# A change to a kernel

A Trainium2 kernel in Tile. Each change is traced through the code before it is run; then its result is given, and at the end why.

## The inputs

From the reference program:

~~~python
kernel_name = 'mk_gnn_resnorm_d1_gnn_r8_dc64ba'
_drawn_inputs = setup_inputs
def setup_inputs(seed: int=0):
    np.random.seed(seed)
    _w = jnp.asarray
    def _rec_inputs():
        import jax
        import jax.numpy as jnp
        _gk = jax.random.key(seed)
        x = -0.001812 + 1 * jax.random.normal(jax.random.fold_in(_gk, 1), (12500, 32), jnp.float32)
        _s = jax.random.randint(jax.random.fold_in(_gk, 2), (200000,), 0, 12500, jnp.int32)
        _d = jax.random.randint(jax.random.fold_in(_gk, 3), (200000,), 0, 12500, jnp.int32)
        _loop = jnp.arange(12500, dtype=jnp.int32)
        src = jnp.concatenate([_s, _d, _loop])
        dst = jnp.concatenate([_d, _s, _loop])
        _o = jnp.argsort(dst, stable=True)
        src = src[_o]
        dst = dst[_o]
        edge_attr_10 = jax.random.uniform(jax.random.fold_in(_gk, 12), (412500, 10), jnp.float32, 0.0, 0.999998)
        edge_attr_3 = 0.00158508 + 0.999651 * jax.random.normal(jax.random.fold_in(_gk, 13), (412500, 3), jnp.float32)
        edge_weight = jax.random.uniform(jax.random.fold_in(_gk, 14), (412500,), jnp.float32, 0.0, 0.999997)
        return (x, src, dst, edge_attr_10, edge_attr_3, edge_weight)
    x, src, dst, edge_attr_10, edge_attr_3, edge_weight = _rec_inputs()
    def _L0_gnn_setup():
        import jax, jax.numpy as jnp
        import numpy as np
        SQRT3 = 3.0 ** 0.5
        def _mlp(emb, w1, w2):
            h = jax.nn.relu(emb @ w1 / jnp.sqrt(jnp.float32(w1.shape[0])))
            return h @ w2 / jnp.sqrt(jnp.float32(w2.shape[0]))
        key = jax.random.key(seed)
        ks = jax.random.split(key, 10)
        N, E = (1250, 20000)
        x = jax.random.normal(ks[0], (N, 32), jnp.float32)
        edge_src = jax.random.randint(ks[1], (E,), 0, N)
        edge_dst = jax.random.randint(ks[2], (E,), 0, N)
        edge_vec = jax.random.normal(ks[3], (E, 3), jnp.float32)
        emb = jax.random.uniform(ks[4], (E, 10), jnp.float32)
        norm = jax.random.uniform(ks[5], (E,), jnp.float32)
        fc1_w1 = jax.random.normal(ks[6], (10, 16), jnp.float32)
        fc1_w2 = jax.random.normal(ks[7], (16, 512), jnp.float32)
        fc2_w1 = jax.random.normal(ks[8], (10, 16), jnp.float32)
        fc2_w2 = jax.random.normal(ks[9], (16, 384), jnp.float32)
        return dict(x=x, edge_src=edge_src, edge_dst=edge_dst, edge_vec=edge_vec, emb=emb, norm=norm, num_nodes=N, fc1_w1=fc1_w1, fc1_w2=fc1_w2, fc2_w1=fc2_w1, fc2_w2=fc2_w2)
    _L0_gnn_all = _L0_gnn_setup()
    _L0_gnn_in = {k: v for k, v in _L0_gnn_all.items() if k in ('fc1_w1', 'fc1_w2', 'fc2_w1', 'fc2_w2')}
    del _L0_gnn_all
    return {'x': x, 'src': src, 'dst': dst, 'edge_attr_10': edge_attr_10, 'edge_attr_3': edge_attr_3, 'edge_weight': edge_weight, 'L0_gnn_fc1_w1': _L0_gnn_in['fc1_w1'], 'L0_gnn_fc1_w2': _L0_gnn_in['fc1_w2'], 'L0_gnn_fc2_w1': _L0_gnn_in['fc2_w1'], 'L0_gnn_fc2_w2': _L0_gnn_in['fc2_w2']}
def setup_inputs(seed=0):
    import zlib
    import numpy as np
    out = dict(_drawn_inputs(seed))
    spreads = {}
    factors = {}
    for name, (base, spread) in spreads.items():
        noise = np.random.default_rng([zlib.crc32(name.encode()), seed]).standard_normal(out[name].shape)
        drawn = base * np.exp(spread * noise) if base else spread * noise
        out[name] = jnp.asarray(drawn.astype(out[name].dtype))
    for name, factor in factors.items():
        out[name] = (out[name] * factor).astype(out[name].dtype)
    return out
~~~

## The kernel

This version passes the check below.

~~~python
from contextlib import ExitStack
from types import SimpleNamespace
import concourse.bass as bass
import concourse.tile as tile
from concourse import mybir
from concourse.masks import make_identity
from concourse._compat import with_exitstack
F32 = mybir.dt.float32
BF16 = mybir.dt.bfloat16
I32 = mybir.dt.int32
AF = mybir.ActivationFunctionType
OP = mybir.AluOpType
AX = mybir.AxisListType
PSUM = bass.MemoryType.PSUM
DRAM = bass.MemoryType.DRAM
P = 128
NJ = 4
NT = 4
BE = P * NT
GE = NJ * BE
C = NJ * NT
WIN = P // NJ
CH = 8
SQRT3 = 3.0**0.5
EPS = 1e-5
@with_exitstack
def gnn(ctx, tc, a, acc):
    nc = tc.nc
    N, D = a["x"].shape
    NG = a["src"].shape[1] // C
    H = 16
    nt, nv, ns, ng, sy = nc.tensor, nc.vector, nc.scalar, nc.gpsimd, nc.sync
    const = ctx.enter_context(tc.tile_pool(name="const", bufs=1))
    dram = ctx.enter_context(tc.tile_pool(name="dram", bufs=1, space=DRAM))
    ident = const.tile([P, P], F32, name="ident")
    make_identity(nc, ident)
    negI = const.tile([P, P], BF16, name="negI")
    nv.tensor_scalar_mul(negI, ident, -1.0)
    r1 = const.tile([P, 4, 4, 8], F32, name="r1")
    nv.memset(r1, 0.0)
    for k in range(4):
        nv.tensor_reduce(r1[:, k, k, :], ident.rearrange("p (h w) -> p w h", w=8), AX.X, OP.add)
    jk = const.tile([P, NJ, 4], F32, name="jk")
    nv.tensor_reduce(jk, ident.rearrange("p (j k u) -> p j k u", j=NJ, k=4), AX.X, OP.add)
    jm = const.tile([P, NJ], F32, name="jm")
    nv.tensor_reduce(jm, jk, AX.X, OP.add)
    r2 = const.tile([P, 2, 2, 2, NJ, 4], F32, name="r2")
    nv.memset(r2, 0.0)
    for w in range(2):
        nv.tensor_add(r2[:, 0, w, w, :, 0], jk[:, :, 0], jk[:, :, 1])
        nv.tensor_copy(r2[:, 0, w, w, :, 1], jk[:, :, 2])
        nv.tensor_copy(r2[:, 0, w, w, :, 2], jk[:, :, 3])
        nv.tensor_add(r2[:, 1, w, w, :, 0], jk[:, :, 0], jk[:, :, 1])
        nv.tensor_add(r2[:, 1, w, w, :, 1], jk[:, :, 2], jk[:, :, 3])
    perm = const.tile([P, NJ, 2, 2, 8], F32, name="perm")
    for q in range(2):
        nv.tensor_copy(perm[:, :, q], ident.rearrange("p (j q k u) -> p j q k u", j=NJ, q=2, k=2)[:, :, 0])
    iota_i = const.tile([P, P], I32, name="iota_i")
    ng.iota(iota_i, pattern=[[1, P]], base=0, channel_multiplier=0)
    iota = const.tile([P, P], F32, name="iota")
    nv.tensor_copy(iota, iota_i)
    lane_i = const.tile([P, 1], I32, name="lane_i")
    ng.iota(lane_i, pattern=[[0, 1]], base=0, channel_multiplier=1)
    lane = const.tile([P, 1], F32, name="lane")
    nv.tensor_copy(lane, lane_i)
    nlane = const.tile([P, 1], F32, name="nlane")
    nv.tensor_copy(nlane, lane)
    for j in range(1, NJ):
        nv.scalar_tensor_tensor(nlane, jm[:, j:j + 1], -float(WIN * j), nlane, op0=OP.mult, op1=OP.add)
    lower = const.tile([P, P], F32, name="lower")
    ng.memset(lower, 1.0)
    ng.affine_select(lower, lower, pattern=[[-1, P]], compare_op=OP.is_ge, fill=0.0, base=0, channel_multiplier=1)
    spare = const.tile([P, 1], F32, name="spare")
    nv.tensor_scalar(spare, lane, float(N), None, op0=OP.add)
    w1bd = const.tile([NJ * 10, 2, H, NJ], F32, name="w1bd")
    wt = const.tile([96, 4, P], BF16, name="wt")
    wl = const.tile([P, 8, 2, 4, 8], BF16, name="wl")
    idx_g = const.tile([P, NG], I32, name="idx_g")
    idx_s = const.tile([P, NG], I32, name="idx_s")
    nw0 = const.tile([P, NG], F32, name="nw0")
    nwoff = const.tile([P, NG], F32, name="nwoff")
    d0 = const.tile([P, NG, NJ], F32, name="d0")
    stray = const.tile([1, 1], I32, name="stray")
    sy.dma_start(acc[0:N, :], a["x"])
    with tc.tile_pool(name="pre", bufs=1) as pre:
        zero = pre.tile([P, D], F32, name="zero")
        nv.memset(zero, 0.0)
        sy.dma_start(acc[N:N + P, :], zero)
        nv.memset(w1bd, 0.0)
        w1t = pre.tile([NJ * 10, 2, H], F32, name="w1t")
        for j in range(NJ):
            for l, w in enumerate((a["fc1_w1"], a["fc2_w1"])):
                sy.dma_start(w1t[j * 10:(j + 1) * 10, l, :], w)
        nv.tensor_scalar_mul(w1t, w1t, 1.0 / 10.0**0.5)
        jten = pre.tile([NJ * 10, NJ], F32, name="jten")
        nv.tensor_reduce(jten, ident[:NJ * 10, :NJ * 10].rearrange("p (j e) -> p j e", e=10), AX.X, OP.add)
        for j in range(NJ):
            nv.tensor_mul(w1bd[:, :, :, j], w1t, jten[:, j:j + 1, None].to_broadcast([NJ * 10, 2, H]))
        def parts(dst, w, shape, tag):
            d = pre.tile(shape, F32, name=f"d{tag}")
            nv.tensor_copy(dst[:, 0], w)
            nv.tensor_sub(d, w, dst[:, 0])
            nv.tensor_copy(dst[:, 1], d)
            nv.tensor_sub(d, d, dst[:, 1])
            nv.tensor_copy(dst[:, 2], d)
        a1 = 1.0 / 32.0**0.5
        wa = pre.tile([16, 4, H, 8], F32, name="wa")
        for ty in range(4):
            sy.dma_start(wa[:, ty], a["fc1_w2"][:, ty * 128:(ty + 1) * 128].rearrange("h (u w) -> u h w", w=8))
        nv.tensor_scalar_mul(wa, wa, 0.25 * a1)
        nv.tensor_scalar_mul(wa[:, 2], wa[:, 2], SQRT3)
        wap = pre.tile([16, 3, 4, P], BF16, name="wap")
        parts(wap, wa.rearrange("u t h w -> u t (h w)"), [16, 4, P], "a")
        was = dram.tile([4, 16, 3, P], BF16, name="was")
        for ty in range(4):
            sy.dma_start(was[ty], wap[:, :, ty, :])
        for ty in range(4):
            b = 0
            for n in (3, 2, 1):
                sy.dma_start(wt[b:b + 16 * n, ty, :], was[ty, :, 0:n, :])
                b += 16 * n
        wb = pre.tile([H, 6, 8, 8], F32, name="wb")
        sy.dma_start(wb.rearrange("h t u w -> h (t u w)"), a["fc2_w2"])
        nv.tensor_scalar_mul(wb, wb, 0.25 * 0.25)
        nv.tensor_scalar_mul(wb[:, 4], wb[:, 4], SQRT3)
        wr = pre.tile([H, 8, 2, 4, 8], F32, name="wr")
        for q, kinds in enumerate(((0, 1, 5, 5), (2, 3, 4, 5))):
            for k, ty in enumerate(kinds):
                nv.tensor_copy(wr[:, :, q, k, :], wb[:, ty].rearrange("h u w -> h w u"))
        wbp = pre.tile([H, 3, 512], BF16, name="wbp")
        parts(wbp, wr.rearrange("h w q k u -> h (w q k u)"), [H, 512], "b")
        wbs = dram.tile([H, 3, 512], BF16, name="wbs")
        sy.dma_start(wbs, wbp)
        b = 0
        wlf = wl.rearrange("p w q k u -> p (w q k u)")
        for n in (3, 3, 2):
            sy.dma_start(wlf[b:b + 16 * n, :], wbs[:, 0:n, :])
            b += 16 * n
        w0 = pre.tile([P, NG], F32, name="w0")
        woff = pre.tile([P, NG], F32, name="woff")
        drow = pre.tile([P, NG, NT, NJ], I32, name="drow")
        sy.dma_start(drow.rearrange("p g t j -> p (g t j)"), a["dst"][0:1, :].to_broadcast([P, NG * C]))
        nv.tensor_copy(d0, drow[:, :, 0, :])
        nv.tensor_scalar_mul(w0, d0[:, :, 0], jm[:, 0:1])
        for j in range(1, NJ):
            nv.scalar_tensor_tensor(w0, d0[:, :, j], jm[:, j:j + 1], w0, op0=OP.mult, op1=OP.add)
        nv.tensor_scalar(w0, w0, nlane, None, op0=OP.add)
        nv.tensor_sub(woff, w0, d0[:, :, 0])
        nv.tensor_scalar_mul(nw0, w0, -1.0)
        nv.tensor_scalar_mul(nwoff, woff, -1.0)
        nv.tensor_scalar(idx_g, w0, float(N - 1), None, op0=OP.min)
        nv.tensor_scalar(idx_s, d0[:, :, 0], lane, None, op0=OP.add)
        dall = pre.tile([P, NG, NT, NJ], I32, name="dall")
        sy.dma_start(dall.rearrange("p g t j -> p (g t j)"), a["dst"])
        dlf = pre.tile([P, NG, NT, NJ], F32, name="dlf")
        nv.tensor_copy(dlf, dall)
        nv.tensor_sub(dlf, dlf, d0[:, :, None, :].to_broadcast([P, NG, NT, NJ]))
        lim = pre.tile([P, 4], F32, name="lim")
        nv.tensor_reduce(lim[:, 0:1], dlf.rearrange("p g t j -> p (g t j)"), AX.X, OP.max)
        nv.tensor_reduce(lim[:, 1:2], woff, AX.X, OP.max)
        nv.tensor_reduce(lim[:, 2:3], dlf.rearrange("p g t j -> p (g t j)"), AX.X, OP.min)
        nv.tensor_reduce(lim[:, 3:4], woff, AX.X, OP.min)
        nv.tensor_scalar(lim[:, 0:1], lim[:, 0:1], WIN - 0.5, None, op0=OP.is_gt)
        nv.tensor_scalar(lim[:, 1:2], lim[:, 1:2], P - 0.5, None, op0=OP.is_gt)
        nv.tensor_scalar(lim[:, 2:4], lim[:, 2:4], -0.5, None, op0=OP.is_lt)
        one = pre.tile([P, 1], F32, name="one")
        nv.memset(one, 1.0)
        with tc.tile_pool(name="pre_ps", bufs=1, space=PSUM) as pps:
            pl = pps.tile([1, 4], F32, name="pl")
            nt.matmul(pl, one, lim, start=True, stop=True)
            out_of = pre.tile([1, 1], F32, name="out_of")
            nv.tensor_reduce(out_of, pl, AX.X, OP.add)
            nv.tensor_copy(stray, out_of)
    def stages(w, ps, dr):
        def chunk(q, n, g0):
            c = n * C
            tb = w.tile([P, CH, 7 * C], F32, name="tb", bufs=2)
            si = w.tile([P, CH * C], I32, name="si", bufs=2)
            v = w.tile([P, 3, CH * C], F32, name="v", bufs=1)
            sq = w.tile([P, 3, CH * C], F32, name="sq", bufs=1)
            n2 = w.tile([P, CH * C], F32, name="n2", bufs=1)
            y = w.tile([P, CH * C], F32, name="y", bufs=1)
            z = w.tile([P, CH * C], F32, name="z", bufs=1)
            q["tb"], q["si"] = tb, si
            n2, y, z = n2[:, :c], y[:, :c], z[:, :c]
            r = tb[:, :n, 0:48].rearrange("p g (k c) -> p k g c", k=3)
            rz = tb[:, :n, 32:48]
            sg = tb[:, :n, 80:96]
            def by_group(x):
                return x.rearrange("p (g c) -> p g c", c=C)
            sy.dma_start(v[:, :, :c], a["vec"][:, :, bass.ds(g0 * C, c)])
            sy.dma_start(tb[:, :n, 96:112], by_group(a["weight"][:, bass.ds(g0 * C, c)]))
            sy.dma_start(si[:, :c], a["src"][:, bass.ds(g0 * C, c)])
            yield
            ns.activation(sq[:, :, :c], v[:, :, :c], AF.Square)
            yield
            ng.tensor_add(n2, sq[:, 0, :c], sq[:, 1, :c])
            yield
            ng.tensor_add(n2, n2, sq[:, 2, :c])
            yield
            ns.activation(z, n2, AF.Sqrt)
            yield
            nv.reciprocal(y, z)
            yield
            ng.tensor_mul(z, n2, y)
            yield
            ng.tensor_mul(z, z, y)
            yield
            nv.tensor_scalar(z, z, -0.5, 1.5, op0=OP.mult, op1=OP.add)
            yield
            ng.tensor_mul(y, y, z)
            yield
            ng.tensor_mul(r, v[:, :, :c].rearrange("p k (g c) -> p k g c", c=C),
                          by_group(y)[:, None].to_broadcast([P, 3, n, C]))
            yield
            nv.tensor_scalar(sg, rz, 0.0, 2.0, op0=OP.is_ge, op1=OP.mult)
            nv.tensor_scalar(sg, sg, -1.0, None, op0=OP.add)
            yield
            ng.tensor_mul(by_group(z), sg, rz)
            yield
            nv.tensor_scalar(z, z, 1.0, None, op0=OP.add)
            nv.reciprocal(y, z)
            yield
            ng.tensor_mul(tb[:, :n, 48:80].rearrange("p g (k c) -> p k g c", k=2), r[:, 0:2],
                          by_group(y)[:, None].to_broadcast([P, 2, n, C]))
        def views(t):
            tb = t["q"]["tb"][:, t["i"], :]
            t["r"] = tb[:, 0:48].rearrange("p (k c) -> p k c", k=3)
            t["p"] = tb[:, 48:80].rearrange("p (k c) -> p k c", k=2)
            t["s"] = tb[:, 80:96]
            t["n"] = tb[:, 96:112]
        def start(t):
            g = t["g"]
            t["xg"] = w.tile([P, C, 2, D], F32, name="xg", bufs=2)
            xw = t["xw"] = w.tile([P, D], F32, name="xw", bufs=3)
            ng.indirect_dma_start(out=xw, out_offset=None, in_=a["x"],
                                  in_offset=bass.IndirectOffsetOnAxis(ap=idx_g[:, g:g + 1], axis=0))
        def gather(t, c):
            i = t["i"] * C + c
            ng.indirect_dma_start(out=t["xg"][:, c, 0, :], out_offset=None, in_=a["x"],
                                  in_offset=bass.IndirectOffsetOnAxis(ap=t["q"]["si"][:, i:i + 1], axis=0))
        def load(t):
            g = t["g"]
            em = t["em"] = w.tile([NJ * 10, BE], F32, name="em", bufs=2)
            sy.dma_start(em, a["emb"][g])
            dt = t["dt"] = w.tile([P, BE], I32, name="dt", bufs=2)
            for j in range(NJ):
                sy.dma_start(dt[j * WIN:(j + 1) * WIN, :], a["dst_t"][g, j:j + 1, :].to_broadcast([WIN, BE]))
        def is_zero(x, y, bias):
            ns.activation(x, y, AF.Abs, bias=bias)
            ns.activation(x, x, AF.Relu, bias=1.0, scale=-1.0)
        def onehot(t):
            g = t["g"]
            oh = t["oh"] = w.tile([P, BE], F32, name="oh", bufs=1)
            is_zero(oh, t["dt"], nw0[:, g:g + 1])
            bd = t["bd"] = w.tile([P, NJ, D], F32, name="bd", bufs=1)
            ng.tensor_mul(bd, t["xw"][:, None, :].to_broadcast([P, NJ, D]), jm[:, :, None].to_broadcast([P, NJ, D]))
        def dest(t):
            px = ps.tile([P, NT, NJ * D], F32, name="px", tag="misc", bufs=2)
            for k in range(NT):
                nt.matmul(px[:, k, :], t["oh"][:, k * P:(k + 1) * P], t["bd"].rearrange("p j d -> p (j d)"), start=True, stop=True)
            ns.activation(t["xg"][:, :, 1, :], px.rearrange("p t (j d) -> p (t j) d", j=NJ), AF.Copy)
        def places(t):
            po = ps.tile([P, NT, P], F32, name="pt", tag="misc", bufs=2)
            for k in range(NT):
                nt.matmul(po[:, k, :], t["oh"][:, k * P:(k + 1) * P], ident, is_transpose=True, start=(k == 0), stop=True,
                          skip_group_check=True)
            oe = t["oe"] = w.tile([P, C, WIN], F32, name="oe", bufs=6)
            ns.activation(oe.rearrange("p c n -> p (c n)"), po.rearrange("p t q -> p (t q)"), AF.Copy)
        def rotate(t, n):
            xg = t["xg"]
            xt = xg.rearrange("p (t j) s d -> p t j s d", t=NT)
            if n == 0:
                t["fe"] = w.tile([P, NT, 4, 2, 8, NJ], F32, name="fe", bufs=2)
                t["m"] = w.tile([P, 3, C * 2, 8], F32, name="m", bufs=1)
            fe, m = t["fe"], t["m"]
            def kind(k):
                return fe[:, :, k].rearrange("p t s u j -> p t j s u")
            al = kind(1).rearrange("p t j s u -> p t j (s u)")
            dd = m[:, 0]
            ddt = dd.rearrange("p (t j s) u -> p t j (s u)", t=NT, s=2)
            ddc = dd.rearrange("p (c s) u -> p c (s u)", s=2)
            pd = m[:, 1:3].rearrange("p k (c s) u -> p k c (s u)", s=2)
            if n == 0:
                ns.activation(kind(0), xt[:, :, :, :, 0:8], AF.Copy)
                for s in range(2):
                    nv.tensor_mul(m.rearrange("p k (c s) u -> p k c s u", s=2)[:, :, :, s],
                                  xg[:, :, s, 8:32].rearrange("p c (k u) -> p k c u", k=3),
                                  t["r"][:, :, :, None].to_broadcast([P, 3, C, 8]))
            elif n == 1:
                nv.tensor_add(m[:, 0], m[:, 0], m[:, 1])
            elif n == 2:
                nv.tensor_add(al, ddt, m[:, 2].rearrange("p (t j s) u -> p t j (s u)", t=NT, s=2))
            elif n == 3:
                nv.tensor_mul(dd.rearrange("p (c s) u -> p c s u", s=2), xg[:, :, :, 24:32],
                              t["s"][:, :, None, None].to_broadcast([P, C, 2, 8]))
            elif n == 4:
                nv.tensor_add(ddt, ddt, al)
            elif n == 5:
                nv.tensor_mul(pd, ddc[:, None].to_broadcast([P, 2, C, 16]), t["p"][:, :, :, None].to_broadcast([P, 2, C, 16]))
            else:
                k = n - 6
                nv.tensor_sub(kind(2 + k), xt[:, :, :, :, 8 + 8 * k:16 + 8 * k],
                              m[:, 1 + k].rearrange("p (t j s) u -> p t j s u", t=NT, s=2))
        def split(pt, f3, lo, k, func=AF.Copy, scale=1.0):
            if k:
                nt.matmul(pt[lo:, :], negI[lo:, lo:], f3[lo:, k - 1, :], start=False, stop=True, skip_group_check=True)
            if func == AF.Copy:
                ns.activation(f3[lo:, k, :], pt[lo:, :], AF.Copy)
            else:
                ns.activation(f3[lo:, k, :], pt[lo:, :], func, scale=scale if k < 2 else 1.0)
        def feat(t, kp, k):
            fe = t["fe"]
            if k == 0:
                t["pf"] = pf = ps.tile([P, BE], F32, name="pf", tag="misc", bufs=2)
                for i in range(NT):
                    src = fe[:, i, 2 * kp:2 * kp + 2].rearrange("p k s u j -> p (k s u j)")
                    nt.matmul(pf[:, i * P:(i + 1) * P], src, ident, is_transpose=True, start=(i == 0), stop=True, skip_group_check=True)
                t["f3"] = w.tile([P, 3, BE], BF16, name="f3", bufs=2)
            split(t["pf"], t["f3"], 0, k)
            if k == 2:
                sc = t["sc", kp] = dr.tile([3, P, BE], BF16, name=f"sc{kp}")
                sy.dma_start(sc.rearrange("a l n -> l a n"), t["f3"])
        def stack(t, kd):
            sc = t["sc", kd // 2]
            k = kd % 2
            st = t["st", kd] = w.tile([96, NJ, BE], BF16, name=f"st{kd}", bufs=2)
            b = 0
            for part, rep in enumerate((3, 2, 1)):
                src = sc[part, k * 64:(k + 1) * 64, :].rearrange("(i j) n -> i (j n)", j=NJ)
                sy.dma_start(st[b:b + 16 * rep].rearrange("p j n -> p (j n)"), src[:, None, :].to_broadcast([16, rep, NJ * BE]))
                b += 16 * rep
        def hidden(t, k):
            if k == 0:
                ph = t["ph"] = ps.tile([P, BE], F32, name="ph", tag="misc", bufs=2)
                nt.matmul(ph, w1bd.rearrange("p l h j -> p (l h j)"), t["em"], start=True, stop=True)
                t["h3"] = w.tile([P, 3, BE], BF16, name="h3", bufs=1)
            split(t["ph"], t["h3"], 64, k, AF.Relu, 1.0 - 2.0**-8)
            if k == 0:
                h1 = w.tile([64, BE], F32, name="h1", bufs=1)
                ns.activation(h1, t["ph"][0:64, :], AF.Relu)
                s1 = t["s1"] = dr.tile([64, BE], F32, name="s1")
                sy.dma_start(s1, h1)
            if k == 2:
                s2 = t["s2"] = dr.tile([3, 64, BE], BF16, name="s2")
                sy.dma_start(s2.rearrange("a l n -> l a n"), t["h3"][64:128])
        def stack_h(t):
            hr = t["hr"] = w.tile([P, NJ, BE], F32, name="hr", bufs=2)
            sy.dma_start(hr.rearrange("p j n -> p (j n)"),
                         t["s1"].rearrange("(i j) n -> i (j n)", j=NJ)[:, None, :].to_broadcast([16, 8, NJ * BE]))
            h2 = t["h2"] = w.tile([P, NJ, BE], BF16, name="h2", bufs=3)
            b = 0
            for part, rep in enumerate((3, 3, 2)):
                src = t["s2"][part].rearrange("(i j) n -> i (j n)", j=NJ)
                sy.dma_start(h2[b:b + 16 * rep].rearrange("p j n -> p (j n)"), src[:, None, :].to_broadcast([16, rep, NJ * BE]))
                b += 16 * rep
        def first_fill(t, s):
            kp, j = divmod(s, NJ)
            pw = ps.tile([P, 2, BE], F32, name="pw", tag="pw", bufs=2)
            st = [t["st", k] for k in (2 * kp, 2 * kp + 1)]
            if kp == 0:
                for q in range(2):
                    nt.matmul(pw[:, q], wt[:, 2 * q], st[0][:, j], start=True, stop=False)
                    nt.matmul(pw[:, q], wt[:, 2 * q + 1], st[1][:, j], start=False, stop=True)
            else:
                for q in range(2):
                    nt.matmul(pw[:, q], wt[:, 3], st[q][:, j], start=True, stop=True)
            t["pw1", s] = pw
        def first_mul(t, s):
            pw = t.pop(("pw1", s))
            kp, j = divmod(s, NJ)
            pr = w.tile([P, 2, BE], F32, name="p1", bufs=5)
            nv.tensor_mul(pr, pw, t["hr"][:, None, j].to_broadcast([P, 2, BE]))
            t.setdefault("p1", {})[kp, j] = pr
        def first_sum(t, k):
            if k == 0:
                t["pb"] = ps.tile([P, BE], F32, name="pb", bufs=1)
            pb = t["pb"]
            for j in range(NJ):
                nt.matmul(pb[32 * j:32 * j + 32, :], r1[:, k].rearrange("p a b -> p (a b)"), t["p1"][k // 2, j][:, k % 2],
                          start=(k == 0), stop=(k == 3))
        def between(t, k):
            if k == 0:
                g12 = t["g12"] = w.tile([P, 2, BE], F32, name="g12", bufs=2)
                ns.activation(g12[:, 0], t["pb"], AF.Copy)
            else:
                g12 = t["g12"]
                pq = ps.tile([P, BE], F32, name="pq", tag="pb", bufs=1)
                nt.matmul(pq, perm.rearrange("p a b c d -> p (a b c d)"), g12[:, 0], start=True, stop=True)
                ns.activation(g12[:, 1], pq, AF.Copy)
        WS = ((0, 2), (4, 6), (1, 3), (5, 7))
        def second_fill(t, s):
            q, m = divmod(s, 4)
            pw = ps.tile([P, 2, BE], F32, name="pw", tag="pw", bufs=2)
            for i, wi in enumerate(WS[m]):
                for j in range(NJ):
                    nt.matmul(pw[32 * j:32 * j + 32, i], wl[:, wi, q].rearrange("p k u -> p (k u)"), t["h2"][:, j], start=True, stop=True)
            t["pw2", s] = pw
        def second_mul(t, s):
            pw = t.pop(("pw2", s))
            q, m = divmod(s, 4)
            pr = w.tile([P, 2, BE], F32, name="p2", bufs=4)
            nv.tensor_mul(pr, pw, t["g12"][:, None, q].to_broadcast([P, 2, BE]))
            t.setdefault("p2", {})[q, m] = pr
        def second_sum(t, q, v):
            if v == 0:
                t["po", q] = ps.tile([P, BE], F32, name="po", bufs=1)
            po = t["po", q]
            for m in (2 * v, 2 * v + 1):
                for i, wi in enumerate(WS[m]):
                    c = wi // 2
                    nt.matmul(po[32 * c:32 * c + 32, :], r2[:, q, v].rearrange("p a b c -> p (a b c)"), t["p2"][q, m][:, i],
                              start=(v == 0), stop=(v == 1))
            if v == 1:
                if q == 0:
                    t["o"] = w.tile([P, 2, BE], F32, name="o", bufs=2)
                ns.activation(t["o"][:, q], po, AF.Copy)
        def out_t(t, q):
            pe = ps.tile([P, NT, 8, NJ, 4], F32, name="pe", tag="misc", bufs=2)
            for k in range(NT):
                nt.matmul(pe[:, k].rearrange("p w j o -> p (w j o)"), t["o"][:, q, k * P:(k + 1) * P], ident, is_transpose=True,
                          start=(k == 0), stop=True, skip_group_check=True)
            if q == 0:
                t["ms"] = w.tile([P, 5, C, 8], F32, name="ms", bufs=2)
                t["ce"] = w.tile([P, 3, C, 8], F32, name="ce", bufs=1)
                t["th"] = w.tile([P, 2, C, 8], F32, name="th", bufs=1)
            def ev(dst, o, f):
                ns.activation(dst.rearrange("p (t j) w -> p t j w", t=NT), pe[:, :, :, :, o].rearrange("p t w j -> p t j w"), f)
            if q == 0:
                ev(t["th"][:, 1], 0, AF.Tanh)
                ev(t["ce"][:, 0], 1, AF.Copy)
                ev(t["ce"][:, 1], 2, AF.Copy)
            else:
                ev(t["th"][:, 0], 0, AF.Tanh)
                ev(t["ce"][:, 2], 1, AF.Copy)
        def back(t, n):
            ce, ms = t["ce"], t["ms"]
            if n == 0:
                t["tw"] = w.tile([P, 3, C, 8], F32, name="tw", bufs=1)
                t["td"] = w.tile([P, 2, C, 8], F32, name="td", bufs=1)
            tw, td = t["tw"], t["td"]
            r, sg = t["r"], t["s"]
            if n == 0:
                nv.tensor_mul(tw[:, 0:2], ce[:, 0:2], t["p"][:, :, :, None].to_broadcast([P, 2, C, 8]))
            elif n == 1:
                nv.tensor_add(td[:, 0], tw[:, 0], tw[:, 1])
            elif n == 2:
                nv.tensor_sub(td[:, 1], td[:, 0], ce[:, 2])
            elif n == 3:
                nv.tensor_mul(tw, td[:, 1, None].to_broadcast([P, 3, C, 8]), r[:, :, :, None].to_broadcast([P, 3, C, 8]))
            elif n == 4:
                nv.tensor_sub(ms[:, 2:4], ce[:, 0:2], tw[:, 0:2])
            elif n == 5:
                nv.tensor_mul(td[:, 0], td[:, 0], sg[:, :, None].to_broadcast([P, C, 8]))
            elif n == 6:
                nv.scalar_tensor_tensor(ms[:, 4], td[:, 0], -1.0, tw[:, 2], op0=OP.mult, op1=OP.subtract)
            elif n == 7:
                nv.tensor_mul(ms[:, 0:2], t["th"], t["n"][:, None, :, None].to_broadcast([P, 2, C, 8]))
            else:
                nv.tensor_mul(ms[:, 2:5], ms[:, 2:5], ms[:, 0, None].to_broadcast([P, 3, C, 8]))
        def shift(t):
            sh = t["sh"] = w.tile([P, P], F32, name="sh", bufs=1)
            is_zero(sh, iota, nwoff[:, t["g"]:t["g"] + 1])
        def add(t, k):
            g = t["g"]
            if k == 0:
                pm = t["pm"] = ps.tile([P, 2, D], F32, name="pm", tag="misc", bufs=2)
                for i in range(NT):
                    for j in range(NJ):
                        nt.matmul(pm[32 * j:32 * j + 32, 0, :], t["oe"][:, i * NJ + j, :], t["ms"][:, 1:5, i * NJ + j, :],
                                  start=(i == 0), stop=(i == NT - 1))
                sm = t["sm"] = w.tile([P, D], F32, name="sm", bufs=2)
                ns.activation(sm, pm[:, 0, :], AF.Copy)
            elif k == 1:
                pm = t["pm"]
                nt.matmul(pm[:, 1, :], t["sh"], t["sm"], start=True, stop=True)
                tot = t["tot"] = w.tile([P, D], F32, name="tot", bufs=2)
                ns.activation(tot, pm[:, 1, :], AF.Copy)
            else:
                ng.indirect_dma_start(out=acc, out_offset=bass.IndirectOffsetOnAxis(ap=idx_s[:, g:g + 1], axis=0),
                                      in_=t["tot"], in_offset=None, compute_op=OP.add)
        def load_any(i):
            q = {}
            for _ in chunk(q, 1, i):
                pass
            t = {"g": i, "i": 0, "q": q}
            views(t)
            di = w.tile([P, C], I32, name="di")
            sy.dma_start(di, a["dst"][:, bass.ds(i * C, C)])
            em = t["em"] = w.tile([NJ * 10, BE], F32, name="em", bufs=2)
            sy.dma_start(em, a["emb"][bass.ds(i, 1)].rearrange("o e n -> (o e) n"))
            xg = t["xg"] = w.tile([P, C, 2, D], F32, name="xg", bufs=2)
            for c in range(C):
                for s, idx in enumerate((q["si"], di)):
                    ng.indirect_dma_start(out=xg[:, c, s, :], out_offset=None, in_=a["x"],
                                          in_offset=bass.IndirectOffsetOnAxis(ap=idx[:, c:c + 1], axis=0))
            t["df"] = w.tile([P, C], F32, name="df")
            nv.tensor_copy(t["df"], di)
            return t
        def add_any(t):
            df = t["df"]
            for c in range(C):
                pr = ps.tile([P, P], F32, name="pr", tag="misc")
                nt.transpose(pr, df[:, c:c + 1].to_broadcast([P, P]), ident)
                sel = w.tile([P, P], F32, name="sel")
                cnt = w.tile([P, 1], F32, name="cnt")
                nv.scalar_tensor_tensor(sel, pr, df[:, c:c + 1], lower, op0=OP.is_equal, op1=OP.mult, accum_out=cnt)
                pm = ps.tile([P, D], F32, name="pa", tag="misc")
                nt.matmul(pm, sel, t["ms"][:, 1:5, c, :], start=True, stop=True)
                tot = w.tile([P, D], F32, name="tota")
                ns.activation(tot, pm, AF.Copy)
                off = w.tile([P, 1], F32, name="off")
                nv.tensor_sub(off, spare, df[:, c:c + 1])
                nv.scalar_tensor_tensor(off, cnt, 1.5, off, op0=OP.is_gt, op1=OP.mult)
                row = w.tile([P, 1], I32, name="row")
                nv.tensor_add(row, off, df[:, c:c + 1])
                ng.indirect_dma_start(out=acc, out_offset=bass.IndirectOffsetOnAxis(ap=row, axis=0),
                                      in_=tot, in_offset=None, compute_op=OP.add)
        return SimpleNamespace(**{k: v for k, v in locals().items() if callable(v)})
    def windows(f):
        jobs = []
        def at(g, off, fn, *args):
            jobs.append((S * g + off, len(jobs), fn, args))
        S = 16
        for g in range(NG):
            if g % CH == 0:
                q = {}
                n = min(CH, NG - g)
                steps = f.chunk(q, n, g)
                for i in range(15):
                    at(g, -66 if i == 0 else -62 + 1.25 * i, next, steps, None)
            t = {"g": g, "i": g % CH, "q": q}
            at(g, -34, f.views, t)
            at(g, -46, f.start, t)
            for c in range(C):
                at(g, -45.9 + c, f.gather, t, c)
            at(g, -34, f.load, t)
            at(g, -28.5, f.onehot, t)
            at(g, -27.5, f.dest, t)
            for n in range(8):
                at(g, -25.5 + n, f.rotate, t, n)
            for k in range(3):
                at(g, -15.5 + k, f.feat, t, 0, k)
                at(g, -14.4 + k, f.hidden, t, k)
                at(g, -11.5 + k, f.feat, t, 1, k)
            for k in range(2):
                at(g, -12 + k, f.stack, t, k)
                at(g, -8 + k, f.stack, t, 2 + k)
            at(g, -10, f.stack_h, t)
            for s in range(8):
                at(g, 2 * s, f.first_mul, t, s)
                at(g, 2 * s - 1.1, f.first_fill, t, s)
                at(g, 19 + 2 * s, f.second_mul, t, s)
                at(g, 19 + 2 * s - 1.1, f.second_fill, t, s)
            for k in range(4):
                at(g, (7.3, 8.3, 15.3, 16.3)[k], f.first_sum, t, k)
                at(g, (22.3, 26.3, 30.3, 34.3)[k], f.second_sum, t, k // 2, k % 2)
            at(g, 16.4, f.between, t, 0)
            at(g, 20.3, f.between, t, 1)
            at(g, 42.5, f.out_t, t, 0)
            at(g, 43.5, f.out_t, t, 1)
            for n in range(9):
                at(g, 44.6 + n, f.back, t, n)
            at(g, 50.7, f.shift, t)
            at(g, -26.4, f.places, t)
            at(g, 55.5, f.add, t, 0)
            at(g, 56.5, f.add, t, 1)
            at(g, 58, f.add, t, 2)
        for _, _, fn, args in sorted(jobs, key=lambda j: j[:2]):
            fn(*args)
    def anywhere(f):
        with tc.For_i(0, NG, 1) as i:
            t = f.load_any(i)
            for n in range(8):
                f.rotate(t, n)
            for k in range(3):
                f.feat(t, 0, k)
            for k in range(3):
                f.feat(t, 1, k)
            for k in range(3):
                f.hidden(t, k)
            for k in range(4):
                f.stack(t, k)
            f.stack_h(t)
            for s in range(8):
                f.first_fill(t, s)
                f.first_mul(t, s)
                if s % 4 == 3:
                    f.first_sum(t, s // 4 * 2)
                    f.first_sum(t, s // 4 * 2 + 1)
            f.between(t, 0)
            f.between(t, 1)
            for s in range(8):
                f.second_fill(t, s)
                f.second_mul(t, s)
                if s % 2:
                    f.second_sum(t, s // 4, s % 4 // 2)
            f.out_t(t, 0)
            f.out_t(t, 1)
            for n in range(9):
                f.back(t, n)
            f.add_any(t)
    def pools(body):
        with ExitStack() as e:
            body(stages(e.enter_context(tc.tile_pool(name="w", bufs=2)),
                        e.enter_context(tc.tile_pool(name="ps", bufs=2, space=PSUM)),
                        e.enter_context(tc.tile_pool(name="dr", bufs=3, space=DRAM))))
    n_stray = nc.values_load(stray, min_val=0, max_val=4 * P)
    with tc.If(n_stray == 0) as cmp:
        pools(windows)
    with cmp.Else():
        pools(anywhere)
def layer_norm(tc, acc, out):
    nc = tc.nc
    N, D = out.shape
    NP = max(p for p in range(1, P + 1) if N % p == 0)
    NB = N // NP
    with tc.tile_pool(name="fin", bufs=1) as fin:
        xs = fin.tile([NP, NB, D], F32, name="xs")
        xf = xs.rearrange("p n d -> p (n d)")
        nc.sync.dma_start(xf, acc[0:N, :].rearrange("(p n) d -> p (n d)", p=NP))
        m = fin.tile([NP, NB], F32, name="m")
        nc.vector.tensor_reduce(m, xs, AX.X, OP.add)
        nc.vector.tensor_scalar_mul(m, m, 1.0 / D)
        nc.vector.tensor_sub(xs, xs, m[:, :, None].to_broadcast([NP, NB, D]))
        sq = fin.tile([NP, NB, D], F32, name="sq")
        nc.vector.tensor_mul(sq, xs, xs)
        v = fin.tile([NP, NB], F32, name="v")
        nc.vector.tensor_reduce(v, sq, AX.X, OP.add)
        nc.vector.tensor_scalar(v, v, 1.0 / D, EPS, op0=OP.mult, op1=OP.add)
        s = fin.tile([NP, NB], F32, name="s")
        y = fin.tile([NP, NB], F32, name="y")
        nc.scalar.activation(s, v, AF.Sqrt)
        nc.vector.reciprocal(y, s)
        nc.vector.tensor_mul(s, v, y)
        nc.vector.tensor_mul(s, s, y)
        nc.vector.tensor_scalar(s, s, -0.5, 1.5, op0=OP.mult, op1=OP.add)
        nc.vector.tensor_mul(y, y, s)
        nc.vector.tensor_mul(xs, xs, y[:, :, None].to_broadcast([NP, NB, D]))
        nc.sync.dma_start(out.rearrange("(p n) d -> p (n d)", p=NP), xf)
def program(tc, a, out):
    N, D = out.shape
    with tc.manual_schedule():
        with tc.tile_pool(name="acc", bufs=1, space=DRAM) as pool:
            acc = pool.tile([N + P, D], F32, name="acc")
            gnn(tc, a, acc)
            layer_norm(tc, acc, out)
def layout(x, src, dst, edge_attr_10, edge_attr_3, edge_weight,
           L0_gnn_fc1_w1, L0_gnn_fc1_w2, L0_gnn_fc2_w1, L0_gnn_fc2_w2):
    import numpy as np
    n = len(src)
    ng = -(-n // GE)
    fill = ng * GE - n
    def groups(a, last=True):
        a = np.asarray(a)
        pad = np.repeat(a[-1:], fill, 0) if last else np.zeros((fill,) + a.shape[1:], a.dtype)
        return np.concatenate([a, pad]).reshape((ng, NJ, NT, P) + a.shape[1:])
    def cols(a):
        return np.ascontiguousarray(np.moveaxis(a, (3, 0, 2, 1), (0, -3, -2, -1))).reshape(P, *a.shape[4:], -1)
    x = np.asarray(x)
    d = groups(dst)
    return {
        "x": np.ascontiguousarray(x[:, columns()]),
        "src": cols(groups(src)),
        "dst": cols(d),
        "dst_t": d.reshape(ng, NJ, BE),
        "emb": np.ascontiguousarray(groups(edge_attr_10).reshape(ng, NJ, BE, 10).swapaxes(2, 3)).reshape(ng, NJ * 10, BE),
        "vec": cols(groups(edge_attr_3)),
        "weight": cols(groups(edge_weight, False)),
        "fc1_w1": np.ascontiguousarray(L0_gnn_fc1_w1),
        "fc1_w2": np.ascontiguousarray(L0_gnn_fc1_w2),
        "fc2_w1": np.ascontiguousarray(L0_gnn_fc2_w1),
        "fc2_w2": np.ascontiguousarray(L0_gnn_fc2_w2),
    }
def columns():
    return [*range(8)] + [8 + 3 * u + k for k in range(3) for u in range(8)]
def unlayout(o):
    import numpy as np
    return np.ascontiguousarray(o[:, np.argsort(columns())])
def kernel(x, src, dst, edge_attr_10, edge_attr_3, edge_weight,
           L0_gnn_fc1_w1, L0_gnn_fc1_w2, L0_gnn_fc2_w1, L0_gnn_fc2_w2):
    import concourse.bacc as bacc
    from concourse.bass_utils import run_bass_kernel_spmd
    arrays = layout(x, src, dst, edge_attr_10, edge_attr_3, edge_weight,
                    L0_gnn_fc1_w1, L0_gnn_fc1_w2, L0_gnn_fc2_w1, L0_gnn_fc2_w2)
    nc = bacc.Bacc("TRN2", target_bir_lowering=False, num_devices=1)
    args = {name: nc.dram_tensor(name, a.shape, mybir.dt.from_np(a.dtype), kind="ExternalInput").ap()
            for name, a in arrays.items()}
    out = nc.dram_tensor("out", x.shape, F32, kind="ExternalOutput").ap()
    with tile.TileContext(nc) as tc:
        program(tc, args, out)
    return unlayout(run_bass_kernel_spmd(nc, [arrays], core_ids=[0]).results[0]["out"])
~~~

## The check

Each version is built for the chip and then run in the instruction-level simulator with its race detector on. The run must end, and the outputs must be finite and agree with the reference within bounds. A version can fail by a data race, a semaphore race, a deadlock, NaN or inf, wrong values, a read of memory that it has not written, or a refusal by the build. The simulator fills memory that was never written with NaN and refuses most reads of bytes that still belong to an earlier tile. Tile gives a tile its slot at its first write; tiles of one tag take their slots in the order in which the code first writes them, while other ready work may be reordered; a deadlock over slots is found when the kernel is built.

## Change 1, to the kernel above

~~~diff
--- before.py
+++ after.py
@@ -422,8 +422,8 @@
                           start=(k == 0), stop=True, skip_group_check=True)
             if q == 0:
                 t["ms"] = w.tile([P, 5, C, 8], F32, name="ms", bufs=2)
-                t["ce"] = w.tile([P, 3, C, 8], F32, name="ce", bufs=1)
-                t["th"] = w.tile([P, 2, C, 8], F32, name="th", bufs=1)
+                t["ce"] = w.tile([P, 3, C, 8], F32, name="ce", bufs=2)
+                t["th"] = w.tile([P, 2, C, 8], F32, name="th", bufs=2)
             def ev(dst, o, f):
                 ns.activation(dst.rearrange("p (t j) w -> p t j w", t=NT), pe[:, :, :, :, o].rearrange("p t w j -> p t j w"), f)
             if q == 0:
@@ -530,42 +530,42 @@
                 for i in range(15):
                     at(g, -66 if i == 0 else -62 + 1.25 * i, next, steps, None)
             t = {"g": g, "i": g % CH, "q": q}
-            at(g, -34, f.views, t)
-            at(g, -46, f.start, t)
+            at(g, -42, f.views, t)
+            at(g, -41, f.start, t)
             for c in range(C):
-                at(g, -45.9 + c, f.gather, t, c)
-            at(g, -34, f.load, t)
-            at(g, -28.5, f.onehot, t)
-            at(g, -27.5, f.dest, t)
+                at(g, -40.9 + c, f.gather, t, c)
+            at(g, -33, f.load, t)
+            at(g, -24.5, f.onehot, t)
+            at(g, -21.5, f.dest, t)
+            at(g, -19.8, f.places, t)
             for n in range(8):
-                at(g, -25.5 + n, f.rotate, t, n)
+                at(g, -19.5 + n, f.rotate, t, n)
             for k in range(3):
-                at(g, -15.5 + k, f.feat, t, 0, k)
-                at(g, -14.4 + k, f.hidden, t, k)
-                at(g, -11.5 + k, f.feat, t, 1, k)
+                at(g, -18.4 + k, f.hidden, t, k)
+                at(g, -15.6 + 2 * k, f.feat, t, 0, k)
+                at(g, (-10.4, -9.4, -7.4)[k], f.feat, t, 1, k)
             for k in range(2):
-                at(g, -12 + k, f.stack, t, k)
-                at(g, -8 + k, f.stack, t, 2 + k)
-            at(g, -10, f.stack_h, t)
+                at(g, -9.5 + k, f.stack, t, k)
+                at(g, -4.5 + k, f.stack, t, 2 + k)
+            at(g, -14, f.stack_h, t)
             for s in range(8):
                 at(g, 2 * s, f.first_mul, t, s)
                 at(g, 2 * s - 1.1, f.first_fill, t, s)
                 at(g, 19 + 2 * s, f.second_mul, t, s)
                 at(g, 19 + 2 * s - 1.1, f.second_fill, t, s)
             for k in range(4):
-                at(g, (7.3, 8.3, 15.3, 16.3)[k], f.first_sum, t, k)
-                at(g, (22.3, 26.3, 30.3, 34.3)[k], f.second_sum, t, k // 2, k % 2)
-            at(g, 16.4, f.between, t, 0)
-            at(g, 20.3, f.between, t, 1)
-            at(g, 42.5, f.out_t, t, 0)
-            at(g, 43.5, f.out_t, t, 1)
+                at(g, (7.3, 9.3, 15.3, 17.3)[k], f.first_sum, t, k)
+                at(g, (22.3, 27.3, 30.3, 35.3)[k], f.second_sum, t, k // 2, k % 2)
+            at(g, 17.4, f.between, t, 0)
+            at(g, 21.4, f.between, t, 1)
+            at(g, 28.6, f.out_t, t, 0)
+            at(g, 40.2, f.out_t, t, 1)
             for n in range(9):
-                at(g, 44.6 + n, f.back, t, n)
-            at(g, 50.7, f.shift, t)
-            at(g, -26.4, f.places, t)
-            at(g, 55.5, f.add, t, 0)
-            at(g, 56.5, f.add, t, 1)
-            at(g, 58, f.add, t, 2)
+                at(g, 41.4 + 0.85 * n, f.back, t, n)
+            at(g, 48.7, f.shift, t)
+            at(g, 50.3, f.add, t, 0)
+            at(g, 51.5, f.add, t, 1)
+            at(g, 53, f.add, t, 2)
         for _, _, fn, args in sorted(jobs, key=lambda j: j[:2]):
             fn(*args)
     def anywhere(f):
~~~

### Trace

1. Diff hunks, in order.
   - `out_t`: `ce` and `th` (tags of pool `w`) go from `bufs=1` to `bufs=2`.
   - `windows`, front part: `views`, `start`, `gather`, `load`, `onehot`, `dest`, `places`, `rotate`, `hidden`, `feat`, `stack` and `stack_h` get new offsets. Tags touched are `xg`, `xw`, `em`, `dt`, `oh`, `bd`, `oe`, `fe`, `m`, `f3`, `h3`, `h1`, `hr`, `h2`, `st*`, DRAM `sc*`, `s1`, `s2`, and PSUM `misc`.
   - `windows`, middle: `first_sum`, `second_sum`, `between` and `out_t` move. Tags are `p1`, `p2`, `pb`, `po`, `g12`, `o`, `misc`.
   - `windows`, end: `back`, `shift` and `add` move. Tags include `ms`, `ce`, `th`, `tw`, `td`, `sh`, `sm`, `tot`, and PSUM `misc`.
   - No shape, index or arithmetic line changes.

2. Space. `ce` is 3*16*8*4 = 1536 bytes and `th` is 1024, so growth is 2560 bytes per partition. The total is near the limit, so it is added up with NG = 202.
   - Const: eight 512-byte tiles make 4096; `negI` 256, `jk` 64, `jm` 32, four small tiles 128, `wt` and `wl` 2048, four NG tiles at 832 padded make 3328, `d0` 3232, `stray` 32. Sum 13216.
   - `w`: `tb` 7168, `si` 1024, `v` and `sq` 3072, `n2`/`y`/`z` 1536, `xg` 8192, `xw` 384, `em` and `dt` 8192, `oh` 2048, `bd` 512, `oe` 12288, `fe` 8192, `m` 3072, `f3` 6144, four `st` tags 32768, `h3` 3072, `h1` 2048, `hr` 16384, `h2` 12288, `p1` 20480, `g12` 8192, `p2` 16384, `o` 8192, `ms` 5120, `ce` 3072, `th` 2048, `tw` and `td` 2560, `sh` 512, `sm` and `tot` 512. Sum 195456.
   - Total 208672. The Trainium skill's SBUF page gives about 208 KiB usable, which is 212992. About 4.2 KiB remains. The `pre` pool is closed before `w` opens. Any scratch inside `make_identity` is not printed.

3. Is every value created in Python before it is used? `jobs` are sorted by time. The first `next` of a chunk at -66 sets `q`; `views` at -42 follows. The last chunk step is at -62+17.5 = -44.5, before the first `rotate` at -19.5. `start` at -41 creates `xg` before `gather` at -40.9. `load` -33, `onehot` -24.5, `dest` -21.5 and `places` -19.8 are in dependency order. The last gather is at -25.9, before `rotate` 0.

4. Does `feat(0, 0)` at -15.6 now read `fe` too early, since rotates run until -12.5? It transposes `fe[:, i, 0:2]`. Kind 0 is written at n=0 (-19.5) and kind 1 by `nv.tensor_add(al, ddt, ...)` at n=2 (-17.5). The n=4 line `nv.tensor_add(ddt, ddt, al)` only reads `al`. Kinds 2 and 3 come at -13.5 and -12.5, and `feat(1, 0)` is at -10.4. Both reads find their bytes written.

5. `t["f3"]` and `t["pf"]` are overwritten by `feat(1, 0)` at -10.4. The last `feat(0, 2)` is at -15.6+4 = -11.6, so the keys are not clobbered. `sc0` is written at -11.6 and read by `stack` at -9.5 and -8.5; `sc1` is written at -7.4 and read at -4.5 and -3.5. `s1` is written at -18.4 and `s2` at -16.4; `stack_h` reads both at -14. `st0`/`st1` precede `first_fill` 0 at -1.1, and `st2`/`st3` precede fill 4 at 6.9.

6. Slot lifetimes against bufs*16, front part. A tag is sound in program order if its last access comes before the tile `bufs` later is first written.
   - `xg`: -40.9 to -12.5, span 28.4 under 32; group g+2 starts at -8.9.
   - `xw` 16.5 under 48; `em` 14.6 and `dt` 8.5 under 32.
   - `oh`: -24.5 to -19.8, next -8.5. `m`: -19.5 to -12.5, next -3.5. `fe` spans 9.1.
   - `h3`: 2 under 16. `f3` has two tiles a group that do not overlap.
   - `hr`: -14 to 14, span 28 under 32. `h2`: -14 to 31.9, span 45.9 under 48; group g+3 starts at 34.
   - `st2`: -4.5 to 12.9, under 32. `oe`: -19.8 to 50.3, span 70.1 under 96.
   - `tb`: -66 to 112+47.35 = 159.35; chunk +2 starts at 190.

7. PSUM `misc`, two slots, modulo 16: `feat` 0 [0.4, 4.4], `add` [2.3, 3.5], `feat` 1 [5.6, 8.6], `out_t` 1 at 8.2, `dest` 10.5, `places` 12.2, `out_t` 0 at 12.6, `hidden` [13.6, 15.6]. Could three be live? The maximum is two: `feat` 0 with `add`, and `feat` 1 with `out_t` 1. Eight tiles a cycle share the two slots; `feat` 1 is first written after 4.4, `dest` after 8.6. During ramp-up and drain only a subset exists, so demand never exceeds two. Does another matmul clear the bits of an open `pf` between its `split` calls? Two live tiles have different banks, and `start` clears only its own bank, by the skill's PSUM page.

8. `pw`: fills and muls are unchanged, with first fill live [0.9, 2] and second [1.9, 3] modulo 2, so two slots suffice. `pb`: 7.3 to `between` 0 at 17.4; `pq` at 21.4; next `pb` at 23.3. One slot serves all three. `po`: [22.3, 27.3], [30.3, 35.3], next 38.3. All banks: pw 4, misc 2, pb 1, po 1, which is 8.

9. `p1` with five slots. s=0..3 at 0, 2, 4, 6; s=4 at 8 takes the fifth; `first_sum` 1 at 9.3 frees four; s=5 is at 10. Then s=4..7 are held until 17.3, the next group's s=0 at 16 takes the fifth, and its s=1 is at 18. `p2` with four: s2 and s3 (23, 25) live until 27.3 while s4 arrives at 27, three live; s6 and s7 live until 35.3 while the next s0 arrives at 35. No write precedes its release.

10. `g12` 17.4 to 33; `g12[:, 1]` is written at 21.4 before `second_mul` 4 at 27. `o[:, 0]` is written at 27.3 and read by `out_t` 0 at 28.6; `o[:, 1]` at 35.3 and read at 40.2. `o` spans 12.9 under 32.

11. Tail. `ce`: first write 28.6, last read `back` 4 at 44.8, span 16.2; with one slot the next `out_t` 0 at 44.6 would have to wait for that read, and two reach 60.6. `th`: 28.6 to `back` 7 at 47.35, span 18.75 under 32. `tw`/`td`: 41.4 to 46.5, next 57.4. `ms` is first written at 44.8 and last read at 50.3. `back` 0 follows `out_t` 1 at 40.2, so `ce[:, 2]` exists. `back` 8 at 48.2 precedes `add` 0 at 50.3. `sh` 48.7 to 51.5, next 64.7. `tot` 51.5 to 53.

12. Races. All moved accesses remain on tiles whose dependencies Tile orders, and no untracked access was added. The scatters into `acc` keep their group order at 53+16g. The `anywhere` branch sees only the extra `ce` and `th` slots.

13. Weighing. No lifetime exceeds its slots, no read precedes its write, and space fits by about 4 KiB. The riskiest access is `feat(0, 0)` ahead of the later rotates, closed by `nv.tensor_add(al, ...)` at n=2. Remaining doubt lies in the tight `h2` span and the space margin. The forecast is a pass.

Verdict before the run: it passes the check (chance of passing: 91 in 100).

### Result

The version passed the check.

## Why change 1 passed

A near version deadlocked:

~~~text
DeadlockException: Deadlock detected!
Tile pq_965 (needed by I-966, InstMatmult from kernel.py::389) is waiting for a slot of tag 'pb' of pool 'ps' (bufs=1); all of that tag's slots are held by pb_937.
Tile xg_1281 (needed by I-1288, InstDMACopy from kernel.py::240) is waiting for a slot of tag 'xg' (without tag= or offset=, a tile's tag is its name) of pool 'w' (bufs=2); all of that tag's slots are held by xg_672, xg_929.
If the tiles on a line above must be live at the same time, raise bufs= for their tag or give some of them another tag.
  line 690, in kernel: with tile.TileContext(nc) as tc:
~~~

From that version to this one:

~~~diff
--- before.py
+++ after.py
@@ -558,9 +558,9 @@
                 at(g, (22.3, 27.3, 30.3, 35.3)[k], f.second_sum, t, k // 2, k % 2)
             at(g, 17.4, f.between, t, 0)
-            at(g, 24.3, f.between, t, 1)
+            at(g, 21.4, f.between, t, 1)
             at(g, 28.6, f.out_t, t, 0)
-            at(g, 37.2, f.out_t, t, 1)
+            at(g, 40.2, f.out_t, t, 1)
             for n in range(9):
-                at(g, 38.6 + 0.9 * n, f.back, t, n)
+                at(g, 41.4 + 0.85 * n, f.back, t, n)
             at(g, 48.7, f.shift, t)
             at(g, 50.3, f.add, t, 0)
~~~

The slot that decides is tag `pb` with `bufs=1`: `first_sum` allocates `pb` and `between(t, 1)` allocates `pq` under the same tag. Group g+1's `first_sum` 0 is at 16 + 7.3 = 23.3. This version writes group g's `pq` at 21.4, after `between` 0 has read `pb` at 17.4, so the order is `pb`, `pq`, next `pb`, with no overlap.

The near version had `at(g, 24.3, f.between, t, 1)`. There group g+1's `pb` took the slot at 23.3, ahead of `pq`. That `pb` is read out only at 33.4, after `first_sum` matmuls up to 33.3. All but the first of those stand behind the `pq` matmul in the TensorE stream, which `tc.manual_schedule()` keeps in the written order. The message names that pair: `pq_965` waits while `pb_937` holds the slot. `xg_1281` waiting on `xg_672` and `xg_929` is likely a consequence, since the `xg` offsets are not in the differing lines. The other moves (`out_t` 1, `back`) are not needed for this cycle.

The kernel before the change was protected by `at(g, 20.3, f.between, t, 1)`. The rule, from the code and the message: with one slot, a group's last tile of the tag must be allocated before the next group's first when later matmuls into that first tile stand behind it in the TensorE stream.

On a chip. No chip run of this version is shown, and a pass in the simulator leaves that open.

The trace in hindsight. The forecast was right. Step 8 decided it: `pb` from 7.3 to 17.4, `pq` at 21.4, next `pb` at 23.3. The trace's recounted spans and the space sum of 208672 bytes agree with the printed code. The pass settles that the space margin and the `h2` span of 45.9 under 48 were enough for the build. Step 2 left the scratch of `make_identity` open because it is not printed. Step 13 named `feat(0, 0)` as the riskiest access, while the near version broke at the `pb` tag.

To carry over. When offsets in a software-pipelined schedule move, list for each tag with one slot all the tiles that share it, and check that a group's last one is allocated and released before the next group's first.
